# A change to a kernel

A Trainium2 kernel in Tile for eight cores. Each change is traced through the code before it is run; then its result is given, and at the end why.

## The inputs

From the reference program:

~~~python
kernel_name = 'mk_conv_seq_d2_conv_nchw64_06bdce'
~~~

The reference program's inputs, by name, type and shape, before any split over the cores:

~~~text
x: bfloat16 [16, 64, 64, 64]
L0_conv_wq: bfloat16 [64, 64, 1, 1]
L0_conv_q_gamma: bfloat16 [64]
L0_conv_q_beta: bfloat16 [64]
L0_conv_q_mean: bfloat16 [64]
L0_conv_q_var: bfloat16 [64]
L0_conv_wk: bfloat16 [64, 64, 3, 3]
L0_conv_k_gamma: bfloat16 [64]
L0_conv_k_beta: bfloat16 [64]
L0_conv_k_mean: bfloat16 [64]
L0_conv_k_var: bfloat16 [64]
L0_conv_wv: bfloat16 [64, 64, 1, 1]
L0_conv_v_gamma: bfloat16 [64]
L0_conv_v_beta: bfloat16 [64]
L0_conv_v_mean: bfloat16 [64]
L0_conv_v_var: bfloat16 [64]
L0_conv_pos_h: bfloat16 [64, 3, 1]
L0_conv_pos_w: bfloat16 [64, 1, 3]
L0_conv_o_gamma: bfloat16 [64]
L0_conv_o_beta: bfloat16 [64]
L0_conv_o_mean: bfloat16 [64]
L0_conv_o_var: bfloat16 [64]
L1_conv_Wg: bfloat16 [32, 64]
L1_conv_bg: bfloat16 [32]
L1_conv_Wt: bfloat16 [32, 64]
L1_conv_bt: bfloat16 [32]
L1_conv_Wp: bfloat16 [32, 64]
L1_conv_bp: bfloat16 [32]
L1_conv_Ww: bfloat16 [64, 32]
L1_conv_bw: bfloat16 [64]
~~~

## The kernel

This version passes the check below. Parts that the changes do not touch are left out, as marked.

~~~python
import ml_dtypes
import numpy as np
import concourse.bass as bass
import concourse.tile as tile
from concourse import mybir
BF = mybir.dt.bfloat16
F32 = mybir.dt.float32
I32 = mybir.dt.int32
ACT = mybir.ActivationFunctionType
ALU = mybir.AluOpType
AX = mybir.AxisListType
EPS = 1e-5
BOUND = 60.0
def input_shard_spec():
    return {"x": (("core_a", "core_b", "hbm"), None, None, None)}
POOL_EARLY = (2, 5)
POOL_LATE = (6, 7, 8)
def _consts():
    ident = np.eye(128, dtype=np.float32)
    p = np.arange(128)
    ih = np.arange(16)
    m16 = ((p[:, None] // 64 == ih[None, :] // 8) & ((p[:, None] % 64) // 8 == ih[None, :] % 8)).astype(np.float32)
    sab = np.zeros((128, 2, 32), np.float32)
    sab[:, 0, :16] = m16
    sab[:, 1, 16:] = m16
    dsel = np.zeros((128, 2), np.float32)
    dsel[32, 0] = 1.0
    dsel[96, 1] = 1.0
    blk = np.zeros((128, 2), np.float32)
    blk[:64, 0] = 1.0
    blk[64:, 1] = 1.0
    ones = np.zeros((128, 128), np.float32)
    ones[0] = 1.0
    return np.concatenate([ident, -ident, sab.reshape(128, 64), dsel, blk, ones], axis=1)
def kernel(tc, ins, outs):
    nc = tc.nc
    out = outs[0]
    g = {k.replace("L0_conv_", "").replace("L1_conv_", ""): v for k, v in ins.items()}
    cst_np = _consts()
    NCST = cst_np.shape[1]
    cst_d = nc.inline_tensor(cst_np.astype(ml_dtypes.bfloat16), name="consts")
    with (
        tc.sbuf_pool(name="cst", bufs=1) as cp,
        tc.sbuf_pool(name="big", bufs=1) as bp,
        tc.sbuf_pool(name="work", bufs=2) as wp,
        tc.sbuf_pool(name="pp", bufs=4) as ppool,
        tc.tile_pool(name="dr", bufs=1, space=bass.MemoryType.DRAM) as dp,
        nc.allow_low_precision(reason="bf16 attention weights"),
    ):
        xd = [bp.tile([128, 64, 64], BF, name=f"xd{i}") for i in range(2)]
        cst = cp.tile([128, NCST], BF, name="cst")
        wk_n = cp.tile([64, 64, 9], BF, name="wk_n")
        wqv_n = cp.tile([64, 2, 64], BF, name="wqv_n")
        par = cp.tile([32, 128], BF, name="par")
        wl = cp.tile([96, 64], BF, name="wl")
        wwn = cp.tile([64, 32], BF, name="wwn")
        wwd = cp.tile([64, 2, 64], BF, name="wwd")
        ynb = [cp.tile([128, 8, 64], BF, name=f"ynb{k}") for k in range(2)]
        prx = cp.tile([32, 128], BF, name="prx")
        warm = cp.tile([1, 8], F32, name="warm")
        zer = cp.tile([128, 512], BF, name="zer")
        nc.vector.memset(zer[:], 0.0)
        nc.gpsimd.memset(wwd[:], 0.0)
        nc.vector.memset(par[:], 0.0)
        nc.vector.memset(prx[:], 0.0)
        nc.vector.memset(warm[:], 0.0)
        nc.scalar.activation(warm[:], warm[:], ACT.Sqrt)
        pk = cp.tile([32, 128], BF, name="pk")
        nc.vector.memset(pk[:], 0.0)
        kn = ["k_var", "k_gamma", "k_beta", "k_mean"]
        names = [n + s for n in "qvo" for s in ("_var", "_gamma", "_beta", "_mean")]
        def pload(eng, dst, r, src, rep, n):
            eng.dma_start(
                out=dst[r : r + 1, :].rearrange("p (r c) -> p r c", r=rep)[:, :, 0:n],
                in_=src.unsqueeze(0).unsqueeze(0).broadcast_to([1, rep, n]),
            )
        def xload(eng, i, lo, r0, r1):
            s = g["x"][i]
            if lo == 0:
                eng.dma_start(out=xd[i][0:64, r0:r1, :], in_=s[:, r0:r1, :])
            else:
                r1 = min(r1, 63)
                eng.dma_start(out=xd[i][64:128, r0:r1, :], in_=s[:, r0 + 1 : r1 + 1, :])
        nc.sync.dma_start(out=wk_n[:], in_=g["wk"].rearrange("o i a b -> o i (a b)"))
        nc.scalar.dma_start(out=cst[:], in_=cst_d[:, :])
        for r in (0, 1):
            pload(nc.scalar if r % 2 else nc.sync, pk, r, g[kn[r]][:], 2, 64)
        for i in range(2):
            for lo in range(2):
                xload(nc.sync if lo else nc.scalar, i, lo, 0, 16)
        for r in (2, 3):
            pload(nc.scalar if r % 2 else nc.sync, pk, r, g[kn[r]][:], 2, 64)
        for k, nm in enumerate(("wq", "wv")):
            (nc.sync if k else nc.scalar).dma_start(out=wqv_n[:, k, :], in_=g[nm].rearrange("o i a b -> o (i a b)"))
        for k, nm in enumerate(("pos_h", "pos_w")):
            for r in range(2):
                (nc.sync if r else nc.scalar).dma_start(out=prx[3 * k : 3 + 3 * k, 64 * r : 64 * r + 64], in_=g[nm].rearrange("c a b -> (a b) c"))
        for r, nm in enumerate(names):
            pload(nc.gpsimd, par, r, g[nm][:], 2, 64)
        pload(nc.gpsimd, prx, 6, g["bt"][:], 4, 32)
        pload(nc.gpsimd, prx, 7, g["bw"][:], 2, 64)
        pload(nc.gpsimd, prx, 8, g["bg"][:], 2, 32)
        for i in range(2):
            for lo in range(2):
                xload(nc.sync, i, lo, 16, 32)
        for k, nm in enumerate(("Wt", "Wp", "Wg")):
            nc.sync.dma_start(out=wl[32 * k : 32 * k + 32, :], in_=g[nm][:, :])
        nc.sync.dma_start(out=wwn[:], in_=g["Ww"][:, :])
        for i in range(2):
            for lo in range(2):
                xload(nc.sync, i, lo, 32, 64)
        ident = cst[:, 0:128]
        nident = cst[:, 128:256]
        sab = cst[:, 256:320].rearrange("p (a k) -> p a k", a=2)
# ... lines 115 to 117 left out
        wc = cp.tile([128, 8, 64], BF, name="wc")
        wsc = cp.tile([64, 11, 64], BF, name="wsc")
# ... lines 120 to 122 left out
        kE = bp.tile([128, 66, 66], BF, name="kE")
        vE = bp.tile([128, 66, 66], BF, name="vE")
        vO = bp.tile([128, 66, 64], BF, name="vO")
# ... lines 126 to 132 left out
        q = [bp.tile([128, 512], BF, name=f"q{c}") for c in range(8)]
        xm = [bp.tile([128, 512], BF, name=f"xm{c}") for c in range(8)]
        thz = [bp.tile([128, 4096], BF, name=f"thz{i}") for i in range(2)]
        fia = bp.tile([128, 4096], BF, name="fia")
        gta = bp.tile([128, 32, 2, 36], BF, name="gta")
        ysl = bp.tile([128, 8, 264], F32, name="ysl")
        Yall = bp.tile([128, 64, 33], F32, name="Yall")
        wpr = cp.tile([128, 4, 128], BF, name="wpr")
# ... lines 141 to 144 left out
        with tc.psum_pool(name="ps", bufs=1) as psp:
            cnt = {"l0": 0, "f1": 0, "f2": 0, "acc": 0}
            st = {}
            def bank(b, shape, dtype, name):
                return psp.tile(shape, dtype, name=name, tag=f"{name}_{b}", offset=2048 * b)
            def l0t(shape, dtype, name):
                cnt["l0"] += 1
                return bank(cnt["l0"] % 2, shape, dtype, name)
            def mm2(o, w, rhs, start, stop):
                for h in range(2):
                    s = slice(64 * h, 64 * h + 64)
                    nc.tensor.matmul(o[s], w[:, s], rhs, start=start, stop=stop, skip_group_check=True)
            def fill(k):
                wrm = bank(4, [128, 512], F32, "wrm")
                for _ in range(k):
                    nc.tensor.matmul(wrm[:], zer[:, 0:128], zer[:], start=True, stop=True)
            order = [(1, 0), (2, 0), (1, 1), (2, 1), (1, 2), (2, 2), (0, 0), (0, 1), (0, 2)]
            for n, (a, b) in enumerate(order):
                nc.vector.tensor_copy(wsc[:, n, :], wk_n[:, :, 3 * a + b])
            fill(6)
            wtp = l0t([128, 8, 64], BF, "wtp")
            for k in range(3):
                nc.tensor.transpose(wtp[:, k, :], wsc[:, 2 * k : 2 * k + 2].rearrange("p a b -> p (a b)"), ident[:64, :64])
            for k in range(3):
                nc.tensor.transpose(wtp[0:64, 3 + k, :], wsc[:, 6 + k, :], ident[:64, :64])
            nc.vector.tensor_copy(wc[:, 0:3, :], wtp[:, 0:3, :])
            nc.vector.tensor_copy(wc[0:64, 3:6, :], wtp[0:64, 3:6, :])
            def wqvw():
                wtq = bank(7, [64, 2, 64], BF, "wtq")
                for k in range(2):
                    nc.tensor.transpose(wtq[:, k, :], wqv_n[:, k, :], ident[:64, :64])
                nc.vector.tensor_copy(wc[0:64, 6:8, :], wtq[:])
            prm = cp.tile([128, 4, 4], F32, name="prm")
            prm2 = cp.tile([128, 32], F32, name="prm2")
            inv = cp.tile([128, 4], F32, name="inv")
            bia = cp.tile([128, 4], F32, name="bia")
            def bnw(src, o0, n, b):
                o = slice(o0, o0 + n)
                ps = bank(b, [128, 32], BF, "prm_ps")
                nc.tensor.transpose(ps[:], src[:], ident[:32, :32])
                p4 = ps[:, 0 : 4 * n].rearrange("p (n s) -> p n s", s=4)
                nc.vector.tensor_scalar(inv[:, o], p4[:, :, 0], EPS, None, ALU.add)
                nc.scalar.activation(inv[:, o], inv[:, o], ACT.Sqrt)
                nc.vector.tensor_copy(prm[:, o], p4)
            def bnwb(o0, n):
                o = slice(o0, o0 + n)
                nc.vector.reciprocal(inv[:, o], inv[:, o])
                nc.vector.tensor_tensor(inv[:, o], inv[:, o], prm[:, o, 1], ALU.mult)
                nc.vector.tensor_tensor(bia[:, o], inv[:, o], prm[:, o, 3], ALU.mult)
                nc.vector.tensor_tensor(bia[:, o], prm[:, o, 2], bia[:, o], ALU.subtract)
            def bnw2():
                nc.vector.tensor_tensor(inv[:, 2:3], inv[:, 2:3], inv[:, 3:4], ALU.mult)
                nc.vector.tensor_tensor(bia[:, 2:3], bia[:, 2:3], inv[:, 3:4], ALU.mult)
            pos = cp.tile([128, 3, 3], F32, name="pos")
            pos9 = pos[:].rearrange("p a b -> p (a b)")
            def posw():
                px_ps = bank(3, [128, 32], BF, "px_ps")
                nc.tensor.transpose(px_ps[:], prx[:], ident[:32, :32])
                nc.vector.tensor_copy(prm2[:], px_ps[:])
                nc.vector.tensor_tensor(pos[:], prm2[:, 0:3].unsqueeze(2).broadcast_to([128, 3, 3]), prm2[:, 3:6].unsqueeze(1).broadcast_to([128, 3, 3]), ALU.add)
            bth = cp.tile([128, 1], F32, name="bth")
            bwv = cp.tile([128, 1], F32, name="bwv")
            bgc = cp.tile([128, 1], BF, name="bgc")
            wld = cp.tile([96, 2, 64], BF, name="wld")
            wtT, wpT, wgT = (wpr[:, k, :] for k in range(3))
            wwT = wpr[:, 3, :]
            def projw_a():
                nc.scalar.activation(wld[:], wl[:].unsqueeze(1).broadcast_to([96, 2, 64]), ACT.Copy)
                nc.scalar.activation(wwd[:, :, 0:32], wwn[:].unsqueeze(1).broadcast_to([64, 2, 32]), ACT.Copy)
                st["tp"] = tp = bank(7, [128, 8, 64], BF, "tp")
                tpf = tp[:].rearrange("p a b -> p (a b)")
                nc.tensor.transpose(tpf[:, 0:96], wld[:].rearrange("p r c -> p (r c)"), ident[:96, :96])
                nc.tensor.transpose(tpf[:, 128:192], wwd[:].rearrange("p r d -> p (r d)"), ident[:64, :64])
            def projw_b():
                tpf = st["tp"][:].rearrange("p a b -> p (a b)")
                nc.vector.tensor_scalar(bth[:], prm2[:, 6:7], 0.5, None, ALU.mult)
                for i in range(2):
                    sl = slice(64 * i, 64 * i + 64)
                    for k in range(2):
                        nc.vector.tensor_scalar(
                            wpr[sl, k, sl].rearrange("p (r d) -> p r d", r=2),
                            tpf[sl, 32 * k : 32 * k + 32].unsqueeze(1).broadcast_to([64, 2, 32]),
                            0.5 if k == 0 else 1.0, None, ALU.mult,
                        )
                    nc.vector.tensor_copy(wpr[sl, 2, 32 * i : 32 * i + 32], tpf[sl, 64:96])
                    nc.vector.tensor_copy(wpr[sl, 3, sl], tpf[sl, 128:192])
                nc.vector.tensor_copy(bgc[:], prm2[:, 8:9])
            def projw_c():
                bps = bank(6, [128, 1], F32, "bps")
                nc.tensor.matmul(bps[:], wwT, bgc[:], start=True, stop=True)
                nc.vector.tensor_tensor(bwv[:], bps[:], prm2[:, 7:8], ALU.add)
            def convk(c, part):
                r0 = 8 * c
                if part == 0:
                    st["kp"] = l0t([128, 8, 64], F32, "kp")
                kp = st["kp"]
                taps = [(1, 1), (1, 0), (1, 2), (0, 0), (0, 1), (0, 2)]
                for n, (a, b) in list(enumerate(taps))[3 * part : 3 + 3 * part]:
                    widx = b if a == 1 else 3 + b
                    lo = r0 if a == 1 else r0 - 1
                    o0 = max(0, -lo)
                    c0, c1 = (1, 64) if b == 0 else ((0, 63) if b == 2 else (0, 64))
                    for i in range(2):
                        nc.tensor.matmul(
                            kp[64 * i : 64 * i + 64, o0:8, c0:c1], wc[:, widx, :], xd[i][:, lo + o0 : lo + 8, c0 + b - 1 : c1 + b - 1],
                            start=(n == 0), stop=(n == 5), skip_group_check=True,
                        )
            def convk_ev(c, act):
                r0 = 8 * c
                o = kE[:, r0 + 1 : r0 + 9, 1:65]
                if act:
                    nc.scalar.activation(o, st["kp"][:], ACT.Identity, bias=bia[:, 0:1], scale=inv[:, 0:1])
                else:
                    nc.vector.tensor_scalar(o, st["kp"][:], inv[:, 0:1], bia[:, 0:1], ALU.mult, ALU.add)
            def conv1(c, widx, name):
                t = l0t([128, 8, 64], F32, name)
                for i in range(2):
                    nc.tensor.matmul(t[64 * i : 64 * i + 64], wc[:, widx, :], xd[i][:, 8 * c : 8 * c + 8, :], start=True, stop=True, skip_group_check=True)
                return t
            def convq(c):
                qp = conv1(c, 6, "qp")
                if c > 2:
                    q3 = q[c][:].rearrange("p (h w) -> p h w", w=64)
                    nc.vector.tensor_scalar(q3, qp[:], inv[:, 1:2], bia[:, 1:2], ALU.mult, ALU.add)
                    nc.vector.tensor_scalar(q3, q3, 0.0, None, ALU.max)
                    return
                nc.scalar.activation(q[c][:].rearrange("p (h w) -> p h w", w=64), qp[:], ACT.Relu, bias=bia[:, 1:2], scale=inv[:, 1:2])
            def convv(c, act):
                r0 = 8 * c
                vp = conv1(c, 7, "vp")
                vd = vE[:, r0 + 1 : r0 + 9, 1:65]
                if act:
                    nc.scalar.activation(vd, vp[:], ACT.Identity, bias=bia[:, 2:3], scale=inv[:, 2:3])
                else:
                    nc.vector.tensor_scalar(vd, vp[:], inv[:, 2:3], bia[:, 2:3], ALU.mult, ALU.add)
                nc.gpsimd.tensor_copy(vO[:, r0 + 1 : r0 + 9, :], vE[:, r0 + 1 : r0 + 9, 1:65])
            def kpos(c, t0=0, t1=9):
                r0 = 8 * c
                if t0 == 0:
                    st["qk", c] = wp.tile([128, 9, 8, 64], BF, name="kq")
                kq = st["qk", c]
                for t in range(t0, t1):
                    dy, dx = divmod(t, 3)
                    nc.vector.tensor_scalar(kq[:, t], kE[:, r0 + dy : r0 + dy + 8, dx : dx + 64], 0.0, pos9[:, t : t + 1], ALU.max, ALU.add)
            def qkp(c, t0=0, t1=9):
                kq = st["qk", c][:, t0:t1].rearrange("p t h w -> p t (h w)")
                nc.vector.tensor_tensor(kq, kq, q[c][:].unsqueeze(1).broadcast_to([128, t1 - t0, 512]), ALU.mult)
            def logits(c):
                kq = st["qk", c]
                lA = l0t([128, 5, 64], F32, "lA")
                lB = l0t([128, 5, 64], F32, "lB")
                for o, t0, t1 in ((lA, 0, 5), (lB, 5, 9)):
                    for b in range(2):
                        for r in range(4):
                            nc.tensor.matmul(
                                o[32 * r : 32 * r + 32, 0 : t1 - t0, :], sab[:, b, :], kq[:, t0:t1, 2 * r + b, :],
                                start=(b == 0), stop=(b == 1), skip_group_check=True, tile_position=(0, 32 * r),
                            )
                st["lg", c] = lA, lB
                mx = wp.tile([128, 2, 64], F32, name="mx")
                nm = wp.tile([128, 64], BF, name="nm")
                nc.vector.tensor_reduce(mx[:, 0, :], lA[:].rearrange("p t n -> p n t"), AX.X, ALU.max)
                nc.vector.tensor_reduce(mx[:, 1, :], lB[:, 0:4].rearrange("p t n -> p n t"), AX.X, ALU.max)
                nc.vector.tensor_tensor(nm[:], mx[:, 0, :], mx[:, 1, :], ALU.max)
                st["nm", c] = nm
            def submax(c):
                lA, lB = st["lg", c]
                nm = st["nm", c]
                for o, n in ((lA, 5), (lB, 4)):
                    mm2(o[:, 0:n], nident, nm[:].unsqueeze(1).broadcast_to([128, n, 64]), False, True)
                P = wp.tile([128, 9, 64], BF, name="P")
                nc.scalar.activation(P[:, 0:5, :], lA[:], ACT.Exp)
                nc.scalar.activation(P[:, 5:9, :], lB[:, 0:4], ACT.Exp)
                st["P", c] = P
            def dens(c):
                P = st["P", c]
                den = st["lg", c][1][:, 4, :]
                for t in range(9):
                    mm2(den, ident, P[:, t, :], t == 0, t == 8)
                rd = wp.tile([128, 64], BF, name="rd")
                nc.vector.reciprocal(rd[:], den)
                nc.vector.tensor_tensor(P[:], P[:], rd[:].unsqueeze(1).broadcast_to([128, 9, 64]), ALU.mult)
                pd = dp.tile([128, 576], BF, name=f"pd{c}")
                nc.sync.dma_start(out=pd[:], in_=P[:].rearrange("p t n -> p (t n)"))
                st["ab", c] = ab = wp.tile([128, 8, 9, 64], BF, name="ab")
                abf = ab[:].rearrange("(g k) s t n -> k g s (t n)", k=8)
                for k in range(8):
                    (nc.gpsimd if c < 1 and k % 2 else nc.sync).dma_start(out=abf[k], in_=pd[:].rearrange("(s g) f -> g s f", g=16))
            def vwin(E, r0, dx, dy0, ndy):
                src, c0 = (vO, 0) if dx == 1 else (vE, dx)
                v = src[:, r0 + dy0 : r0 + dy0 + 8, c0 : c0 + 64]
                rs = v.ap[1][0]
                return bass.AP(v.tensor, v.offset, [list(v.ap[0]), [rs, ndy], [rs, 8], [1, 64]])
            def abv(c, dx, d0, nd):
                a = st["ab", c][:].rearrange("p s (a b) n -> p b a s n", b=3)
                return a[:, dx, d0 : d0 + nd]
            def ptaps(c):
                return POOL_EARLY if c < 3 else POOL_LATE
            def pvp(c):
                pt = ptaps(c)
                for t in pt:
                    dy, dx = divmod(t, 3)
                    w = abv(c, dx, dy, 1)
                    nc.gpsimd.tensor_tensor(w, vwin(None, 8 * c, dx, dy, 1), w, ALU.mult)
                ab = st["ab", c]
                for t in pt[1:] if c >= 3 else ():
                    o = pt[0]
                    nc.gpsimd.tensor_tensor(ab[:, :, o, :], ab[:, :, o, :], ab[:, :, t, :], ALU.add)
            def pvd(c, dx):
                dys = [dy for dy in range(3) if dy * 3 + dx not in ptaps(c)]
                if not dys:
                    return
                w = abv(c, dx, dys[0], len(dys))
                nc.vector.tensor_tensor(w, vwin(None, 8 * c, dx, dys[0], len(dys)), w, ALU.mult)
            def sig(c, part):
                sord = (0, 3, 6, 1, 4, 7, 8, 2, 5) if c < 3 else (0, 1, 2, 6)
                h = len(sord) - 2 if c < 3 else 3
                if part == 0:
                    st["sm"] = l0t([128, 8, 64], F32, "sm")
                for n, t in list(enumerate(sord))[0 if part == 0 else h : h if part == 0 else len(sord)]:
                    mm2(st["sm"], ident, st["ab", c][:, :, t, :], n == 0, n == len(sord) - 1)
            def sumd(c):
                ab = st["ab", c]
                nc.vector.tensor_tensor(ab[:, :, 0:3, :], ab[:, :, 0:3, :], ab[:, :, 3:6, :], ALU.add)
            def xout(c):
                xo = xm[c][:].rearrange("p (h w) -> p h w", w=64)
                if c < 2:
                    nc.scalar.activation(xo, st["sm"][:], ACT.Relu, bias=bia[:, 3:4])
                else:
                    nc.vector.tensor_scalar(xo, st["sm"][:], bia[:, 3:4], 0.0, ALU.add, ALU.max)
            def pth(c):
                tps = l0t([128, 512], F32, "tps")
                mm2(tps, wtT, xm[c][:], True, True)
                for i in range(2):
                    sl = slice(64 * i, 64 * i + 64)
                    o = thz[i][sl, 512 * c : 512 * c + 512]
                    if c < 2 and i == 0:
                        nc.scalar.activation(o, tps[sl, :], ACT.Identity, bias=bth[sl, :])
                    else:
                        nc.vector.tensor_scalar(o, tps[sl, :], bth[sl, :], None, ALU.add)
            def pfi(c):
                fps = l0t([128, 512], F32, "fps")
                mm2(fps, wpT, xm[c][:], True, True)
                if c < 2:
                    nc.scalar.activation(fi[c], fps[:], ACT.Copy)
                else:
                    nc.vector.tensor_copy(fi[c], fps[:])
            def pgt(c):
                gp = l0t([128, 4, 2, 32], F32, "gp")
                for m in range(4):
                    mm2(gp[:, m].rearrange("p a b -> p (a b)"), xm[c][:, 128 * m : 128 * m + 128], wgT[:, 0:64], True, True)
                nc.vector.tensor_copy(gt[c][:, :, :, 0:32], gp[:])
            acc = {}
            pend = []
            def achunk(j, k):
                n, base = (8 * j + k, 0) if j < 5 else (8 * (j - 5) + k, 3)
                b = base + n // 15
                if b not in acc:
                    acc[b] = bank(2 + b % 3, [128, 15, 33], F32, "acc")
                    nc.tensor.matmul(acc[b][:], zer[:, 0:128], zer[:, 0:495].rearrange("p (a b) -> p a b", b=33), start=True, stop=False, skip_group_check=True)
                return acc[b][:, n % 15, :]
            def av(u):
                j, mts, b0, nb, ps = u
                for k, mt in enumerate(mts):
                    for i in range(2):
                        for b in range(nb):
                            nc.tensor.matmul(
                                achunk(j, 2 * (b0 + b) + i), ps[k][i][:, 128 * b : 128 * b + 128], gta[:, mt, i, 0:33],
                                start=False, stop=(mt == 31), skip_group_check=True,
                            )
            def push(*u):
                pend.append(u)
                if len(pend) > 2:
                    av(pend.pop(0))
            def qk1(o, j, mt, i, b0, nb):
                n0 = 512 * j + 128 * b0
                nc.tensor.matmul(o, fia[:, 128 * mt : 128 * mt + 128], thz[i][:, n0 : n0 + 128 * nb], start=True, stop=True)
            def wide(j, mts, b0=0, nb=4):
                cnt["f2"] += 1
                ft = bank(4 + 2 * (cnt["f2"] % 2), [128, 1024], F32, "fw")
                pt = ppool.tile([128, 1024], BF, tag="p2", name="pw")
# ... lines 426 to 434 left out
            def unit(j, mt):
                fts = []
                for i in range(2):
                    cnt["f1"] += 1
                    fts.append(bank(5 + cnt["f1"] % 3, [128, 512], F32, "ft"))
                    qk1(fts[i][:], j, mt, i, 0, 4)
                ps = []
                for i in range(2):
                    pt = ppool.tile([128, 512], BF, tag=f"p1{i}", name="pt")
                    nc.scalar.activation(pt[:], fts[i][:], ACT.Exp)
                    ps.append(pt[:])
                push(j, [mt], 0, 4, [ps])
            def flush():
                while pend:
                    av(pend.pop(0))
            flg = {}
            def guard_sq(c):
                for k in range(2):
                    flg[k, c] = sq = xd[k][:].rearrange("p h w -> p (h w)")[:, 512 * c : 512 * c + 512]
                    if k:
                        nc.vector.tensor_tensor(sq, fi[c], fi[c], ALU.mult)
                    for i in range(0 if k else 2):
                        sl = slice(64 * i, 64 * i + 64)
                        t = thz[i][sl, 512 * c : 512 * c + 512]
                        nc.vector.tensor_tensor(sq[sl, :], t, t, ALU.mult)
            def guard1():
                flg["n"] = nrm = l0t([128, 2, 32, 2], F32, "nrm")
                for c in range(8):
                    for k in range(2):
                        for m in range(4):
                            nc.tensor.matmul(nrm[:, k, 4 * c + m, :], flg[k, c][:, 128 * m : 128 * m + 128], blk, start=True, stop=True)
                flg["x"] = mx4 = cp.tile([128, 2, 2], BF, name="mx4")
                nc.vector.tensor_reduce(mx4[:], nrm[:].rearrange("p k m i -> p k i m"), AX.X, ALU.max)
            def guard2():
# ... lines 469 to 472 left out
                r4 = cp.tile([1, 4], F32, name="r4")
                r2 = cp.tile([1, 2], F32, name="r2")
                r1 = cp.tile([1, 1], F32, name="r1")
                flg["b"] = fb = cp.tile([1, 1], BF, name="fb")
                flg["i"] = fli = cp.tile([1, 1], I32, name="fli")
# ... lines 478 to 483 left out
            def guard3():
                bc = l0t([128, 1], F32, "bc")
                nc.tensor.matmul(bc[:], ones, flg["b"][:], start=True, stop=True)
                flg["m"] = msk = cp.tile([128, 1], I32, name="msk")
                nc.vector.tensor_copy(msk[:], bc[:])
                flg["r"] = nc.values_load(flg["i"][0:1, 0:1], min_val=0, max_val=1)
            def slow():
                fs = [bank(b, [128, 512], F32, f"sf{b}") for b in range(2)]
                mxs = cp.tile([128, 2, 4], F32, name="mxs")
                mxa = cp.tile([128, 2, 4], F32, name="mxa")
                mxr = cp.tile([128, 2, 4], BF, name="mxr")
                ngr = cp.tile([1, 512], BF, name="ngr")
                psl = cp.tile([128, 512], BF, name="psl")
                thj = cp.tile([128, 2, 512], BF, name="thj")
                fch = cp.tile([128, 512], BF, name="fch")
                gch = cp.tile([128, 4, 2, 36], BF, name="gch")
                yac = cp.tile([128, 264], F32, name="yac")
# ... lines 501 to 534 left out
            def epi_pieces(j, b0=0, nb=4):
# ... lines 536 to 538 left out
                def e1():
                    n0 = 8 * (j - 5) + k0
                    nend = n0 + kn
                    while n0 < nend:
                        n1 = min(nend, (n0 // 15 + 1) * 15)
                        nc.vector.tensor_copy(Yall[:, 40 + n0 : 40 + n1, :], acc[3 + n0 // 15][:, n0 % 15 : n0 % 15 + n1 - n0, :])
                        n0 = n1
                def e2():
                    Y = Yall[:, 8 * j + k0 : 8 * j + k0 + kn, :]
                    nc.vector.copy_predicated(Y.rearrange("p k d -> p (k d)"), flg["m"][:].broadcast_to([128, 33 * kn]), ysl[:, j, 33 * k0 : 33 * (k0 + kn)])
                    rec = wp.tile([128, 8], F32, name="rec")
                    nc.vector.reciprocal(rec[:, 0:kn], Y[:, :, 32])
                    cnt["yn"] = cnt.get("yn", 0) + 1
                    s_["yn"] = yn = ynb[cnt["yn"] % 2]
                    nc.vector.tensor_tensor(yn[:, 0:kn, 0:32], Y[:, :, 0:32], rec[:, 0:kn].unsqueeze(2).broadcast_to([128, kn, 32]), ALU.mult)
                def e2b():
                    yn = s_["yn"]
                    wps = l0t([128, 512], F32, "wps")
                    for b in range(nb):
                        nc.tensor.matmul(wps[:, 128 * b : 128 * b + 128], yn[:, 2 * b : 2 * b + 2, :].rearrange("p i d -> p (i d)"), ident, start=True, stop=True)
                    s_["yT"] = yT = wp.tile([128, 512], BF, name="yT")
                    nc.vector.tensor_copy(yT[:, 0:w], wps[:, 0:w])
                def e3():
                    fin = l0t([128, 512], F32, "fin")
                    nc.tensor.matmul(fin[:, 0:w], wwT, s_["yT"][:, 0:w], start=True, stop=True)
                    yo = wp.tile([128, w], BF, tag=f"yo{nb}", name="yo")
                    nc.vector.scalar_tensor_tensor(yo[:], fin[:, 0:w], bwv[:, 0:1], xm[j][:, 128 * b0 : 128 * b0 + w], ALU.add, ALU.add)
                    evt = wp.tile([128, 8, 9, 64], BF, name="ab")
                    every = evt[:].rearrange("p s t n -> p (s t n)")[:, 0 : 8 * w].rearrange("p (r f) -> p r f", r=8)
# ... lines 568 to 571 left out
                    p0 = 512 * j + 128 * b0
                    nc.sync.dma_start(
                        out=out.rearrange("(r i) c h w -> (i c) r (h w)", i=2)[:, :, p0 : p0 + w], in_=every
                    )
                return [e1, e2, e2b, e3]
            E = mybir.EngineType
            with tc.manual_schedule(engines={E.PE, E.Activation, E.DVE, E.Pool}):
                queue = []
                def u():
                    for _ in range(2 if len(queue) > 12 else 1):
                        if queue:
                            j, mt = queue.pop(0)
                            unit(j, mt)
                fill(6)
                convk(0, 0)
                convk(0, 1)
                kp0 = st["kp"]
                bnw(pk, 0, 1, 5)
                bnwb(0, 1)
                wqvw()
                bnw(par, 1, 3, 6)
                posw()
                convk(1, 0)
                convk(1, 1)
                kp1 = st["kp"]
                st["kp"] = kp0
                convk_ev(0, True)
                bnwb(1, 3)
                kpos(0, 0, 6)
                st["kp"] = kp1
                convk_ev(1, False)
                convq(0)
                kpos(0, 6, 9)
                bnw2()
                fill(5)
                convv(0, True)
                nc.scalar.activation(warm[:], warm[:], ACT.Exp)
                qkp(0)
                for i in range(2):
                    nc.gpsimd.memset(thz[i][64 * (1 - i) : 64 * (1 - i) + 64, :], 0.0)
                def enq(pv):
                    for j in range(min(pv, 4) + 1):
                        for c in [pv] if j < pv or pv > 4 else range(pv + 1):
                            queue.extend((j, 4 * c + m) for m in range(4))
                def ck(c):
                    if c < 8:
                        convk(c, 0)
                        if c > 4:
                            u()
                        convk(c, 1)
                        convk_ev(c, c <= 4)
                def lead():
                    ck(2)
                    projw_a()
                    fill(3)
                    logits(0)
                    projw_b()
                    fill(4)
                    submax(0)
                    fill(3)
                    dens(0)
                    projw_c()
                    convq(1)
                    convv(1, True)
                    kpos(1)
                    convq(2)
                    qkp(1)
                    convv(2, True)
                    ck(3)
                    fill(3)
                def first():
                    pvp(0)
                    logits(1)
                    for dx in range(3):
                        pvd(0, dx)
                    fill(3)
                    submax(1)
                    fill(2)
                    dens(1)
                    kpos(2)
                    fill(3)
                    sig(0, 0)
                    sig(0, 1)
                    xout(0)
                    fill(3)
                    pth(0)
                    pfi(0)
                    fill(4)
                    pgt(0)
                    enq(0)
                    qkp(2, 0, 6)
                    u()
                    qkp(2, 6, 9)
                    u()
                def second():
                    pvp(1)
                    logits(2)
                    u()
                    submax(2)
                    for dx in range(3):
                        pvd(1, dx)
                    u()
                    dens(2)
                    ck(4)
                    fill(2)
                    sig(1, 0)
                    sig(1, 1)
                    xout(1)
                    fill(3)
                    pth(1)
                    pfi(1)
                    fill(3)
                    pgt(1)
                    enq(1)
                def steady(n):
                    nx = n < 7
                    u()
                    if nx:
                        convv(n + 1, False)
                        u()
                        convq(n + 1)
                    pvp(n)
                    u()
                    if nx:
                        kpos(n + 1, 0, 5)
                        u()
                        kpos(n + 1, 5, 9)
                        u()
                    for dx in range(3):
                        pvd(n, dx)
                    if n > 2:
                        sumd(n)
                    u()
                    sig(n, 0)
                    u()
                    sig(n, 1)
                    xout(n)
                    u()
                    pth(n)
                    u()
                    pfi(n)
                    u()
                    pgt(n)
                    enq(n)
                    u()
                    if not nx:
                        return
                    qkp(n + 1, 0, 3)
                    u()
                    qkp(n + 1, 3, 6)
                    u()
                    qkp(n + 1, 6, 9)
                    u()
                    logits(n + 1)
                    u()
                    submax(n + 1)
                    u()
                    dens(n + 1)
                    u()
                    ck(n + 3)
                lead()
                first()
                second()
                for n in range(2, 8):
                    steady(n)
                    u()
                    for c in {3: (0, 1), 4: (2,), 5: (3,), 6: (4,), 7: (5, 6)}.get(n, ()):
                        guard_sq(c)
                    if n == 7:
                        nc.gpsimd.memset(ysl[:], 0.0)
                        for yb in ynb:
                            nc.gpsimd.memset(yb[:], 0.0)
                guard_sq(7)
                while queue:
                    u()
                flush()
                for b in (2, 0, 1):
                    k = 15 if b < 2 else 10
                    nc.vector.tensor_copy(Yall[:, 15 * b : 15 * b + k, :], acc[b][:, 0:k, :])
                todo = []
# ... lines 752 to 757 left out
                ends = {}
                for k, (j, mts, b0, nb) in enumerate(work):
                    ends[j, b0, nb] = k
                fin_at = {k + 2: key for key, k in ends.items()}
                for k, wk in enumerate(work):
                    wide(*wk)
                    step += 1
# ... lines 765 to 782 left out
~~~

## The check

Each version is built for the chip and then run in the instruction-level simulator with its race detector on. The run must end, and the outputs must be finite and agree with the reference within bounds. A version can fail by a data race, a semaphore race, a deadlock, NaN or inf, wrong values, a read of memory that it has not written, or a refusal by the build. The simulator fills memory that was never written with NaN and refuses most reads of bytes that still belong to an earlier tile. Tile gives a tile its slot at its first write; tiles of one tag take their slots in the order in which the code first writes them, while other ready work may be reordered; a deadlock over slots is found when the kernel is built.

## Change 1, to the kernel above

~~~diff
--- before.py
+++ after.py
@@ -38,6 +38,9 @@
     g = {k.replace("L0_conv_", "").replace("L1_conv_", ""): v for k, v in ins.items()}
     cst_np = _consts()
     NCST = cst_np.shape[1]
+    rr = np.arange(128)
+    sel_np = ((rr[:, None, None] % 32) == 16 * np.arange(2)[None, :, None] + rr[None, None, :] // 8).astype(np.float32).reshape(128, 256)
+    sel_d = nc.inline_tensor(sel_np.astype(ml_dtypes.bfloat16), name="selb_c")
     cst_d = nc.inline_tensor(cst_np.astype(ml_dtypes.bfloat16), name="consts")
     with (
         tc.sbuf_pool(name="cst", bufs=1) as cp,
@@ -57,12 +60,15 @@
         wwd = cp.tile([64, 2, 64], BF, name="wwd")
         ynb = [cp.tile([128, 8, 64], BF, name=f"ynb{k}") for k in range(2)]
         prx = cp.tile([32, 128], BF, name="prx")
+        prp = cp.tile([32, 128], BF, name="prp")
+        selb = cp.tile([128, 2, 128], BF, name="selb")
         warm = cp.tile([1, 8], F32, name="warm")
         zer = cp.tile([128, 512], BF, name="zer")
         nc.vector.memset(zer[:], 0.0)
         nc.gpsimd.memset(wwd[:], 0.0)
         nc.vector.memset(par[:], 0.0)
         nc.vector.memset(prx[:], 0.0)
+        nc.vector.memset(prp[:], 0.0)
         nc.vector.memset(warm[:], 0.0)
         nc.scalar.activation(warm[:], warm[:], ACT.Sqrt)
         pk = cp.tile([32, 128], BF, name="pk")
@@ -94,7 +100,7 @@
             (nc.sync if k else nc.scalar).dma_start(out=wqv_n[:, k, :], in_=g[nm].rearrange("o i a b -> o (i a b)"))
         for k, nm in enumerate(("pos_h", "pos_w")):
             for r in range(2):
-                (nc.sync if r else nc.scalar).dma_start(out=prx[3 * k : 3 + 3 * k, 64 * r : 64 * r + 64], in_=g[nm].rearrange("c a b -> (a b) c"))
+                (nc.sync if r else nc.scalar).dma_start(out=prp[3 * k : 3 + 3 * k, 64 * r : 64 * r + 64], in_=g[nm].rearrange("c a b -> (a b) c"))
         for r, nm in enumerate(names):
             pload(nc.gpsimd, par, r, g[nm][:], 2, 64)
         pload(nc.gpsimd, prx, 6, g["bt"][:], 4, 32)
@@ -103,6 +109,7 @@
         for i in range(2):
             for lo in range(2):
                 xload(nc.sync, i, lo, 16, 32)
+        nc.sync.dma_start(out=selb[:].rearrange("p a m -> p (a m)"), in_=sel_d[:, :])
         for k, nm in enumerate(("Wt", "Wp", "Wg")):
             nc.sync.dma_start(out=wl[32 * k : 32 * k + 32, :], in_=g[nm][:, :])
         nc.sync.dma_start(out=wwn[:], in_=g["Ww"][:, :])
@@ -176,6 +183,7 @@
                 nc.vector.tensor_copy(wc[0:64, 6:8, :], wtq[:])
             prm = cp.tile([128, 4, 4], F32, name="prm")
             prm2 = cp.tile([128, 32], F32, name="prm2")
+            prm3 = cp.tile([128, 32], F32, name="prm3")
             inv = cp.tile([128, 4], F32, name="inv")
             bia = cp.tile([128, 4], F32, name="bia")
             def bnw(src, o0, n, b):
@@ -198,10 +206,14 @@
             pos = cp.tile([128, 3, 3], F32, name="pos")
             pos9 = pos[:].rearrange("p a b -> p (a b)")
             def posw():
+                pp_ps = bank(2, [128, 32], BF, "pp_ps")
+                nc.tensor.transpose(pp_ps[:], prp[:], ident[:32, :32])
+                nc.vector.tensor_copy(prm3[:], pp_ps[:])
+                nc.vector.tensor_tensor(pos[:], prm3[:, 0:3].unsqueeze(2).broadcast_to([128, 3, 3]), prm3[:, 3:6].unsqueeze(1).broadcast_to([128, 3, 3]), ALU.add)
+            def biasw():
                 px_ps = bank(3, [128, 32], BF, "px_ps")
                 nc.tensor.transpose(px_ps[:], prx[:], ident[:32, :32])
                 nc.vector.tensor_copy(prm2[:], px_ps[:])
-                nc.vector.tensor_tensor(pos[:], prm2[:, 0:3].unsqueeze(2).broadcast_to([128, 3, 3]), prm2[:, 3:6].unsqueeze(1).broadcast_to([128, 3, 3]), ALU.add)
             bth = cp.tile([128, 1], F32, name="bth")
             bwv = cp.tile([128, 1], F32, name="bwv")
             bgc = cp.tile([128, 1], BF, name="bgc")
@@ -324,12 +336,34 @@
                 rd = wp.tile([128, 64], BF, name="rd")
                 nc.vector.reciprocal(rd[:], den)
                 nc.vector.tensor_tensor(P[:], P[:], rd[:].unsqueeze(1).broadcast_to([128, 9, 64]), ALU.mult)
+                if c < 3:
+                    st["ab", c] = wp.tile([128, 8, 9, 64], BF, name="ab")
+                    return
                 pd = dp.tile([128, 576], BF, name=f"pd{c}")
                 nc.sync.dma_start(out=pd[:], in_=P[:].rearrange("p t n -> p (t n)"))
                 st["ab", c] = ab = wp.tile([128, 8, 9, 64], BF, name="ab")
                 abf = ab[:].rearrange("(g k) s t n -> k g s (t n)", k=8)
                 for k in range(8):
-                    (nc.gpsimd if c < 1 and k % 2 else nc.sync).dma_start(out=abf[k], in_=pd[:].rearrange("(s g) f -> g s f", g=16))
+                    nc.sync.dma_start(out=abf[k], in_=pd[:].rearrange("(s g) f -> g s f", g=16))
+            def spread(c, t, b, act):
+                P = st["P", c]
+                o = l0t([128, 8, 64], F32, "sp") if b is None else bank(b, [128, 8, 64], F32, "sp")
+                for r in range(4):
+                    for h in range(2):
+                        nc.tensor.matmul(
+                            o[:, 2 * r + h, :], selb[32 * r : 32 * r + 32, h, :], P[32 * r : 32 * r + 32, t, :],
+                            start=True, stop=True, skip_group_check=True, tile_position=(32 * r, 0),
+                        )
+                dst = st["ab", c][:, :, t, :]
+                if act:
+                    nc.scalar.activation(dst, o[:], ACT.Copy)
+                else:
+                    dy, dx = divmod(t, 3)
+                    nc.vector.tensor_tensor(dst, o[:], vwin(None, 8 * c, dx, dy, 1).rearrange("p a s n -> p (a s) n"), ALU.mult)
+            def pv1(eng, c, t, n=1):
+                dy, dx = divmod(t, 3)
+                w = abv(c, dx, dy, n)
+                eng.tensor_tensor(w, vwin(None, 8 * c, dx, dy, n), w, ALU.mult)
             def vwin(E, r0, dx, dy0, ndy):
                 src, c0 = (vO, 0) if dx == 1 else (vE, dx)
                 v = src[:, r0 + dy0 : r0 + dy0 + 8, c0 : c0 + 64]
@@ -357,8 +391,8 @@
                 w = abv(c, dx, dys[0], len(dys))
                 nc.vector.tensor_tensor(w, vwin(None, 8 * c, dx, dys[0], len(dys)), w, ALU.mult)
             def sig(c, part):
-                sord = (0, 3, 6, 1, 4, 7, 8, 2, 5) if c < 3 else (0, 1, 2, 6)
-                h = len(sord) - 2 if c < 3 else 3
+                sord = (1, 4, 7, 6, 0, 3, 2, 5, 8) if c < 3 else (0, 1, 2, 6)
+                h = 4 if c < 3 else 3
                 if part == 0:
                     st["sm"] = l0t([128, 8, 64], F32, "sm")
                 for n, t in list(enumerate(sord))[0 if part == 0 else h : h if part == 0 else len(sord)]:
@@ -586,20 +620,22 @@
                 convk(0, 0)
                 convk(0, 1)
                 kp0 = st["kp"]
+                posw()
                 bnw(pk, 0, 1, 5)
                 bnwb(0, 1)
                 wqvw()
                 bnw(par, 1, 3, 6)
-                posw()
+                biasw()
                 convk(1, 0)
                 convk(1, 1)
                 kp1 = st["kp"]
                 st["kp"] = kp0
                 convk_ev(0, True)
+                st["kp"] = kp1
+                convk_ev(1, True)
+                kpos(0, 0, 3)
                 bnwb(1, 3)
-                kpos(0, 0, 6)
-                st["kp"] = kp1
-                convk_ev(1, False)
+                kpos(0, 3, 6)
                 convq(0)
                 kpos(0, 6, 9)
                 bnw2()
@@ -622,85 +658,139 @@
                         convk_ev(c, c <= 4)
                 def lead():
                     ck(2)
+                    logits(0)
                     projw_a()
-                    fill(3)
-                    logits(0)
                     projw_b()
-                    fill(4)
+                    fill(2)
                     submax(0)
-                    fill(3)
+                    convq(1)
                     dens(0)
+                    convv(1, True)
+                    for k, t in enumerate((0, 3, 6, 1, 4, 7, 2, 5, 8)):
+                        spread(0, t, (5, 6, 7, 2, 3)[k % 5], True)
+                    pv1(nc.gpsimd, 0, 0)
+                    pv1(nc.gpsimd, 0, 3)
+                    kpos(1)
                     projw_c()
-                    convq(1)
-                    convv(1, True)
-                    kpos(1)
-                    convq(2)
                     qkp(1)
                     convv(2, True)
-                    ck(3)
-                    fill(3)
                 def first():
-                    pvp(0)
                     logits(1)
-                    for dx in range(3):
-                        pvd(0, dx)
-                    fill(3)
+                    pv1(nc.vector, 0, 1, 3)
                     submax(1)
-                    fill(2)
+                    convq(2)
+                    pv1(nc.vector, 0, 6)
+                    pv1(nc.vector, 0, 2, 3)
                     dens(1)
-                    kpos(2)
-                    fill(3)
                     sig(0, 0)
                     sig(0, 1)
                     xout(0)
-                    fill(3)
+                    for k, t in enumerate((0, 3, 6)):
+                        spread(1, t, 5 + k, True)
+                    pv1(nc.gpsimd, 1, 0)
+                    pv1(nc.gpsimd, 1, 3)
+                    spread(1, 1, 3, False)
                     pth(0)
+                    for k, t in enumerate((2, 5, 8)):
+                        spread(1, t, 5 + k, True)
                     pfi(0)
-                    fill(4)
+                    spread(1, 4, 4, False)
+                    spread(1, 7, 3, False)
                     pgt(0)
                     enq(0)
-                    qkp(2, 0, 6)
-                    u()
-                    qkp(2, 6, 9)
-                    u()
+                    pv1(nc.vector, 1, 6)
+                    pv1(nc.vector, 1, 2, 3)
+                    u()
+                    ck(3)
+                    sig(1, 0)
+                    u()
+                    sig(1, 1)
                 def second():
-                    pvp(1)
-                    logits(2)
-                    u()
-                    submax(2)
-                    for dx in range(3):
-                        pvd(1, dx)
-                    u()
-                    dens(2)
-                    ck(4)
-                    fill(2)
-                    sig(1, 0)
-                    sig(1, 1)
                     xout(1)
-                    fill(3)
+                    kpos(2, 0, 4)
+                    u()
                     pth(1)
                     pfi(1)
-                    fill(3)
+                    kpos(2, 4, 9)
                     pgt(1)
                     enq(1)
+                    u()
+                    ck(4)
+                    qkp(2, 0, 5)
+                    u()
+                    convv(3, False)
+                    qkp(2, 5, 9)
+                    u()
+                    logits(2)
+                    u()
+                    submax(2)
+                    convq(3)
+                    u()
+                    dens(2)
+                    kpos(3, 0, 2)
+                    u()
+                    for k, t in enumerate((0, 1, 3, 4, 6, 7, 2, 5, 8)):
+                        spread(2, t, (4, None)[k % 2], t % 3 == 0)
+                        if t == 3:
+                            pv1(nc.gpsimd, 2, 0)
+                            pv1(nc.gpsimd, 2, 3)
+                        if k in (3, 6):
+                            u()
+                    pv1(nc.vector, 2, 6)
+                    sig(2, 0)
+                    u()
+                    sig(2, 1)
+                    xout(2)
+                    u()
+                    pth(2)
+                    pfi(2)
+                    u()
+                    pgt(2)
+                    enq(2)
+                    u()
+                    kpos(3, 2, 9)
+                    u()
+                    qkp(3)
+                    u()
+                    ck(5)
+                    u()
+                    convv(4, False)
+                    u()
+                    convq(4)
+                    u()
+                    logits(3)
+                    u()
+                    submax(3)
+                    u()
+                    dens(3)
+                    u()
+                    kpos(4, 0, 5)
+                    ck(6)
+                    u()
+                    kpos(4, 5, 9)
+                    u()
+                    convv(5, False)
+                    u()
+                    convq(5)
+                    qkp(4, 0, 5)
+                    u()
+                    qkp(4, 5, 9)
+                    u()
                 def steady(n):
-                    nx = n < 7
-                    u()
-                    if nx:
-                        convv(n + 1, False)
-                        u()
-                        convq(n + 1)
+                    hc, hl, hk = (n + d < 8 for d in (3, 1, 2))
+                    u()
                     pvp(n)
-                    u()
-                    if nx:
-                        kpos(n + 1, 0, 5)
-                        u()
-                        kpos(n + 1, 5, 9)
-                        u()
+                    if hl:
+                        logits(n + 1)
                     for dx in range(3):
                         pvd(n, dx)
-                    if n > 2:
-                        sumd(n)
+                    sumd(n)
+                    u()
+                    if hl:
+                        submax(n + 1)
+                    u()
+                    if hl:
+                        dens(n + 1)
                     u()
                     sig(n, 0)
                     u()
@@ -714,25 +804,25 @@
                     pgt(n)
                     enq(n)
                     u()
-                    if not nx:
-                        return
-                    qkp(n + 1, 0, 3)
-                    u()
-                    qkp(n + 1, 3, 6)
-                    u()
-                    qkp(n + 1, 6, 9)
-                    u()
-                    logits(n + 1)
-                    u()
-                    submax(n + 1)
-                    u()
-                    dens(n + 1)
-                    u()
-                    ck(n + 3)
+                    ck(n + 4)
+                    u()
+                    if hk:
+                        kpos(n + 2, 0, 5)
+                        u()
+                        kpos(n + 2, 5, 9)
+                    if hc:
+                        convq(n + 3)
+                        u()
+                    if hk:
+                        qkp(n + 2, 0, 5)
+                        u()
+                        qkp(n + 2, 5, 9)
+                    if hc:
+                        convv(n + 3, False)
                 lead()
                 first()
                 second()
-                for n in range(2, 8):
+                for n in range(3, 8):
                     steady(n)
                     u()
                     for c in {3: (0, 1), 4: (2,), 5: (3,), 6: (4,), 7: (5, 6)}.get(n, ()):
~~~

### Trace

1. The hunks in order.
- `sel_np`/`sel_d`: inline constant [128, 256].
- New SBUF tiles `prp` [32,128] and `selb` [128,2,128], with a memset of `prp`.
- The pos_h/pos_w loads go to `prp` instead of `prx`; one more sync DMA fills `selb`.
- `prm3` is added. `posw` now uses bank 2 and `prp`; `biasw` keeps bank 3 and `prx`.
- `dens` for c < 3 drops the DRAM round trip; c >= 3 uses sync only.
- `spread` is new (matmuls into an `sp` bank, then ACT or DVE into `ab`), and so is `pv1`.
- `sig` has a new tap order and h = 4 for c < 3.
- The prologue, `lead`, `first`, `second` and `steady` are reordered; the loop starts at n = 3.

2. Parameters. `prp` is zeroed, then rows 0:3 and 3:6 are loaded by `prp[3 * k : 3 + 3 * k, ...]`. The transpose reads all 32 rows, so none is unwritten. `prm3[:, 0:3]` and `[:, 3:6]` feed `pos`. `prm2` is still read at columns 6, 7 and 8, which are the `prx` rows loaded by `pload`. `biasw()` precedes `projw_b`. `pos` is written before the first `kpos`.

3. Does `selb` give the right values? `sab` sends b=0 to columns 0:16 and b=1 to 16:32, so P partition 32r+16h+g holds image row 2r+h of head group g, where g = p//8. `selb[k,h,m]` is 1 where k%32 = 16h + m//8. Then `o[m, 2r+h, :]` = P[32r+16h+m//8], the same layout that `"(s g) f -> g s f"` gave with s = 2r+h. The values agree.

4. Is every tap multiplied once? Chunk 0: Pool takes 0 and 3; DVE takes 1,4,7, then 6, then 2,5,8. Chunk 1: Pool 0 and 3; `spread(...False)` 1, 4, 7; DVE 6 and 2,5,8. Chunk 2: t%3 == 0 is a plain copy, multiplied by Pool (0, 3) and DVE (6); the other six are multiplied in `spread`. That is nine each, and `sord` lists nine.

5. Producers before consumers. `kpos(c)` needs chunk c+1 of kE for dy = 2.
- kpos(0,0,3) has dy = 0, and both evacuations precede it anyway.
- kpos(1) follows ck(2), kpos(2) follows ck(3), kpos(3) follows ck(4), kpos(4) follows ck(5), kpos(5) in steady(3) follows ck(6), and kpos(6) in steady(4) follows ck(7) from steady(3).
- The v products need `convv(c+1)`: chunk 0 has convv(1), chunk 1 has convv(2), chunk 2 has convv(3); steady(3) has convv(4), steady(4) has convv(5), and steady(5) has convv(6) from steady(3).
- qkp(5) has convq(5), qkp(6) has convq(6) from steady(3), and qkp(7) has convq(7) from steady(4).
No read is ahead of its write.

6. Do the rotating banks 0 and 1 ever hold a tile past its reuse? The counter is 1 for `wtp`, kp0 is 2, kp1 is 3, convq(0) 4, convv(0) 5, ck(2) 6, lA(0) 7 and lB(0) 8. convq(1) is 9 in bank 1, after lA(0) has been read by Exp. dens(0) still uses lB(0) in bank 0, and convv(1), number 10, is the next bank 0 user, issued afterwards. lA(1) and lB(1) are 12 and 13; convq(2) is 14 in bank 0; dens(1) uses 13 before `sm` 15. sm(1) is number 20, read by `xout(1)` before pfi(1), number 22. lA(2) and lB(2) are 26 and 27; convq(3) is 28; dens(2) finishes with 27 before the first rotating `sp`, number 29. In steady, logits, submax and dens have no other `l0t` between them. No slot cycle arises.

7. Fixed banks against `acc`. `achunk` puts n = 8j+k into banks 2 + n//15 for j < 5. Bank 2 is opened by j=0, bank 3 by j=1 (n = 15), bank 4 by j=3 (n = 30). `sp` uses bank 2 in `lead`, before any unit. Its last use of bank 3 is `spread(1, 7, 3, False)`, before the first `u()` of `first`. Its last use of bank 4 is chunk 2, while j=3 is queued only by enq(3). Bank 7's `tp` is read by `projw_b` before the spreads. `bps` in bank 6 comes after the last `sp` there. This closes.

8. Pools. `ab` has 2 slots: ab2 takes ab0's after sig(0), ab4 takes ab2's after sig(2), and ab(n+1) in steady(n) follows sig(n-1). `kq` 3 follows logits(1). P2 in submax(2) follows every spread(0). SBUF grows by 512 + 256 + 128 bytes.

9. Operand legality in `spread`. The DVE form takes one PSUM input and one SBUF input into bf16 SBUF, which is legal. `vwin(...).rearrange("p a s n -> p (a s) n")` merges a count-1 dimension; whether the builder accepts a step of rs on it is not visible, so nothing rests on it. Stationary `selb[32r:32r+32]` and moving `P[32r:32r+32]` start at row 32r, matching `tile_position=(32 * r, 0)`.

10. Ordering among the eight matmuls of one `spread`. The loop gives r=0: columns 0 and 1; r=1: 2 and 3; r=2: 4 and 5; r=3: 6 and 7, each [128, 64] fp32. All eight go to the same tile `o`, 8 × 64 × 4 = 2048 bytes, exactly one bank, and each writes all four quadrants. Their row groups are 0, 32, 64 and 96. Is queue order enough? The Trainium skill on TensorE says matmuls at distinct row groups run concurrently, starting about 4 ns apart. The Trainium skill on PSUM says different row tiles may not access one bank at the same time, that software must synchronise them, and that such writes from different row tiles of one tiling mode into one bank × quadrant raise the collision error at 4 or more fp32 columns per matmul. Here there are 64 columns, disjoint between matmuls; disjoint columns do not help, since the rule is by bank × quadrant.

11. Does anything order r=0 against r=1? The loop holds only `nc.tensor.matmul` calls, with no reader between them. Between two TensorE instructions Tile gives queue order only, which does not suffice across row tiles. The evacuation waits for the matmuls but does not separate them. `skip_group_check=True` adds no order.

12. Did the earlier code already have this? `logits` uses `tile_position=(0, 32 * r)`, which are column tiles on disjoint partitions, allowed in one bank. `mm2` contracts over all 128 rows. So concurrent row tiles in one bank are new here, first met at `spread(0, 0, 5, True)` in `lead`, and repeated in all 27 spreads.

13. `first_mm` effect: each matmul has start=True and clears the bank's bits, but nothing accumulates and data are not cleared, so the values would stand without the collision.

14. Weighing. Dataflow, slots, banks and values close. What remains is step 10: unordered TensorE writes from four row tiles into one PSUM bank, certain to be issued from the first spread. The forecast is a PSUM bank conflict, counted as a data race. The doubt is whether the simulator models row-tile overlap or treats the TensorE queue as ordered; in the latter case no printed line found here would fail.

Verdict before the run: it fails with a data race (chance of passing: 36 in 100).

### Result

The version failed with a data race.

~~~text
concourse.bass_interp.WorkerRaceCondition: Worker process crashed during simulation: 1 (exit code 1), 2 (exit code 1), 3 (exit code 1), 4 (exit code 1), 5 (exit code 1), 6 (exit code 1), 7 (exit code 1), 8 (exit code 1)
Worker 1 raised bass_rust.PsumBankConflict: PSUM bank conflict (core 0): PE WRITE(sp_448) and the earlier PE WRITE(sp_448) both use PSUM bank 5, partitions 0-31, and nothing orders them: the earlier instruction is PE instruction #234 and engine PE is only synchronized with PE instructions through #226. PSUM collision: two Tensor Engine matmuls from different row tiles (stationary operands at SBUF partitions 0 and 32, tiling mode 32x128) write the same PSUM bank quadrant (partitions 0-127 and 0-127) without ordering. The PE array runs different row tiles of one tiling mode concurrently; on trn2 [cut]
Prior Instruction I-450 :  PE Matmult out=[dt.float32@sp_448_set+64:[[512, 128], [1, 64]]] in=[dt.bfloat16@P_414_set:[[576, 32], [1, 64]], dt.bfloat16@selb_121_set+128:[[256, 32], [1, 128]]] start_tensor_calc=True stop_tensor_calc=True tile_size=(32, 128) tile_position=(0, 0) ldweights=False  layer=timed_kernel
Current Instruction I-451 :  PE Matmult out=[dt.float32@sp_448_set+128:[[512, 128], [1, 64]]] in=[dt.bfloat16@P_414_set+18432:[[576, 32], [1, 64]], dt.bfloat16@selb_121_set+8192:[[256, 32], [1, 128]]] start_tensor_calc=True stop_tensor_calc=True tile_size=(32, 128) tile_position=(32, 0) ldweights=False  layer=timed_kernel
Prior Instruction Traceback:
File "kernel.py", line 822, in kernel
lead()
File "kernel.py", line 670, in lead
spread(0, t, (5, 6, 7, 2, 3)[k % 5], True)
File "kernel.py", line 353, in spread
nc.tensor.matmul(
~~~

## Trying a fix

Steps 10 to 12 already found this fault. The message confirms it in `spread(0, 0, 5, True)`: I-450, `tile_position=(0, 0)`, and I-451, `tile_position=(32, 0)`, both write `sp_448` in PSUM bank 5 without order. The repair needs one row tile per bank, hence full 128-row contractions with eight selectors.

~~~diff
--- before.py
+++ after.py
@@ -40,5 +40,5 @@
     NCST = cst_np.shape[1]
     rr = np.arange(128)
-    sel_np = ((rr[:, None, None] % 32) == 16 * np.arange(2)[None, :, None] + rr[None, None, :] // 8).astype(np.float32).reshape(128, 256)
+    sel_np = (rr[:, None, None] == 16 * np.arange(8)[None, :, None] + rr[None, None, :] // 8).astype(np.float32).reshape(128, 1024)
     sel_d = nc.inline_tensor(sel_np.astype(ml_dtypes.bfloat16), name="selb_c")
     cst_d = nc.inline_tensor(cst_np.astype(ml_dtypes.bfloat16), name="consts")
@@ -62,5 +62,5 @@
         prx = cp.tile([32, 128], BF, name="prx")
         prp = cp.tile([32, 128], BF, name="prp")
-        selb = cp.tile([128, 2, 128], BF, name="selb")
+        selb = cp.tile([128, 8, 128], BF, name="selb")
         warm = cp.tile([1, 8], F32, name="warm")
         zer = cp.tile([128, 512], BF, name="zer")
@@ -349,10 +349,9 @@
                 P = st["P", c]
                 o = l0t([128, 8, 64], F32, "sp") if b is None else bank(b, [128, 8, 64], F32, "sp")
-                for r in range(4):
-                    for h in range(2):
-                        nc.tensor.matmul(
-                            o[:, 2 * r + h, :], selb[32 * r : 32 * r + 32, h, :], P[32 * r : 32 * r + 32, t, :],
-                            start=True, stop=True, skip_group_check=True, tile_position=(32 * r, 0),
-                        )
+                for s in range(8):
+                    nc.tensor.matmul(
+                        o[:, s, :], selb[:, s, :], P[:, t, :],
+                        start=True, stop=True, skip_group_check=True,
+                    )
                 dst = st["ab", c][:, :, t, :]
                 if act:
~~~

Every `spread` matmul now spans all 128 rows, so no two row tiles share a bank. Selector s picks row 16s + m//8, the former 32r + 16h + m//8 with s = 2r + h; finite P rows times zero add nothing. `selb` grows from 512 to 2048 bytes per partition, likely within SBUF. The main remaining risk is a second fault in the reordered schedule that the early crash hid; the printed order shows none. Chance of passing: 80 in 100.

The patched version passed the check.

The run confirms that every `spread` now passes as full 128-row contractions and that no second fault hid behind the first; the patched version was not run on a chip. It cures the fault. It gives up the overlap of the four row tiles and takes 1536 more bytes per partition. "The repair needs one row tile per bank, hence full 128-row contractions" is too strong: a separate bank for each row tile would also meet the rule. No other printed place needs mending.

## Why change 1 failed

The rule comes from the Trainium skill on PSUM: matmuls from different row tiles of one tiling mode must not write one bank × quadrant unordered, even at disjoint columns. Before the change these lines needed no protection, since `dens` spread P through DRAM and no printed matmul used more than one row tile in a bank. A chip would be harmed: the same page reports error 1004 for such writes at 4 or more fp32 columns per matmul. This kernel on a chip: not run.

The trace in hindsight. The forecast was right, and steps 10 and 11 decided it.

Step 7 is false in "`bps` in bank 6 comes after the last `sp` there": `projw_c` runs in `lead`, and `first` then twice calls `spread(1, t, 5 + k, True)` with k = 1, which is bank 6. That does not touch the verdict.

The doubt in step 14 is settled: the checker does model row-tile overlap and does not take the TensorE queue as order between these row tiles. The merge in step 9 is also settled, since the patched version keeps that `rearrange` and passes. The trace named no second fault, and the patched run met none.

To carry over. When a change splits a matmul's contraction into row tiles with `tile_position=(32 * r, 0)`, check that different row tiles never write the same PSUM bank and quadrant without something other than queue order between them, even at disjoint columns.
